# A change to a kernel

A Trainium2 kernel in Tile. Each change is traced through the code before it is run; then its result is given, and at the end why.

## The kernel

This version passes the check below. Parts that the changes do not touch are left out, as marked.

~~~python
from contextlib import ExitStack
import concourse.bass as bass
import concourse.tile as tile
from concourse import bass_isa, mybir
from concourse.masks import make_identity
from concourse._compat import with_exitstack
F32 = mybir.dt.float32
F32R = mybir.dt.float32r
BF16 = mybir.dt.bfloat16
I32 = mybir.dt.int32
I8 = mybir.dt.int8
I16 = mybir.dt.int16
# ... lines 13 to 17 left out
P = 128
R = 128
TAIL = 64
TILES = 4
# ... lines 22 to 52 left out
):
    nc = tc.nc
    N, D = x_in.shape
    H, _, O = w2.shape
    NC = -(-N // R)
    NF = D // P
    O1 = O + 1
    last_rows = N - (NC - 1) * R
    assert last_rows <= TAIL and TAIL + last_rows <= R
    def rows(c):
        return min(R, N - c * R)
    def move(engine, dst, src):
        if dst.shape[0] == last_rows:
            cut = last_rows // 16 * 16
            engine.dma_start(dst[:cut], src[:cut])
            return engine.dma_start(dst[cut:], src[cut:])
        return engine.dma_start(dst, src)
    sizes = [4, 4, 4, 4, 3, 3]
    assert sum(sizes) == NC
# ... lines 72 to 76 left out
    EARLY = NC // 2
    WG = KMAX * R
    def width(cs):
        return min(N, (cs[-1] + 1) * R) - cs[0] * R
# ... lines 81 to 83 left out
    dram = ctx.enter_context(tc.tile_pool(name="dram", bufs=1, space=DRAM))
# ... lines 85 to 139 left out
    corners = [
        (slice(0, last_rows), slice(0, HALF)),
        (slice(TAIL, TAIL + last_rows), slice(HALF, D)),
# ... lines 143 to 159 left out
    def norm(xc, n, scalar=False):
# ... lines 161 to 165 left out
        nc.scalar.activation(rs[:n], mv[:n, 1:2], AF.Sqrt, bias=eps[:n], scale=1.0)
        nc.vector.reciprocal(rs[:n], rs[:n])
        hn = common.tile([P, D], F32, name="hn", tag="t", bufs=3)
        if scalar:
# ... lines 170 to 173 left out
            nc.scalar.activation(hn[:n], xc[:n], AF.Relu, bias=shift[:n], scale=rs[:n])
# ... lines 175 to 308 left out
    assert NC % 2 == 0
# ... lines 310 to 322 left out
    def matmuls(acc, parts, weight, k, m):
        q = 2 if m < NC - 1 else 1
        for i in range(q):
            nc.tensor.matmul(
                acc[:R],
                weight[:, k * R : (k + 1) * R],
# ... lines 329 to 332 left out
    def aggregate(weight_of, parts, before, after, lead=2, ahead=()):
        units = [(g, m) for g in range(len(spans)) for m in range(NC)]
        weight, loaded, acc = {}, {}, {}
        def make(i):
            g, m = units[i]
            weight[i] = weight_of(m, spans[g])
        def multiply(i):
            g, m = units[i]
# ... lines 341 to 344 left out
            for k, c in enumerate(cs):
                matmuls(acc[c], parts[m], weight[i], k, m)
            del weight[i]
# ... lines 348 to 358 left out
        staged(len(units), (0, make), (lead, multiply))
        for c in spans[-1]:
            after(c, acc.pop(c), loaded.pop(c))
    x1 = dram.tile([N, D], F32, name="x1")
    x2 = dram.tile([N, D], F32, name="x2")
    x3 = dram.tile([N, D], F32, name="x3")
    s3 = dram.tile([N, D], F32, name="s3")
    rT = dram.tile([H, NC * R], F32, name="rT")
    with ExitStack() as ring_ctx:
# ... lines 368 to 392 left out
        with tc.tile_pool(name="l0", bufs=2) as wk, ExitStack() as ctx_l0:
            units = [(g, m) for g in range(len(groups)) for m in range(NC)]
            tiles, acc, sums, xs = {}, {}, {}, {}
            pairs, by_rows = {}, {}
            def load0(i):
                g, m = units[i]
# ... lines 399 to 405 left out
                wide = min(gw + P - R, N - c0)
# ... lines 407 to 414 left out
            def fenced(stage):
                def fn(i):
                    with ExitStack() as behind:
# ... lines 418 to 420 left out
                        for ins in (*fences.values(), *early):
                            behind.enter_context(tc.issue_after(ins))
                        stage(i)
                return fn
            def count0(i):
                g, m = units[i]
# ... lines 427 to 473 left out
            def sign0(i):
                g, m = units[i]
                n, gw = rows(m), width(groups[g])
                ar, cum, two = tiles[i]
                nc.scalar.activation(
# ... lines 479 to 482 left out
                    scale=-1.0,
# ... lines 484 to 486 left out
            def multiply0(i):
                g, m = units[i]
# ... lines 489 to 533 left out
            def invert_late(i):
                g, m = units[i]
                if g < len(groups) - 1 and m == NC - 3:
                    invert0(g)
            def evict_late(i):
                g, m = units[i]
                if g < len(groups) - 1 and m == NC - 1:
                    evict0(i)
            def evict0(i):
                g = units[i][0]
                nrm = sums.pop(g)
                for k, c in enumerate(groups[g]):
# ... lines 546 to 556 left out
                    else:
                        ins = nc.scalar.activation(r[:n], po[:n], AF.Relu, scale=nrm[:n, k])
                        fences["act"] = ins.ins
                    eng = nc.gpsimd if g < len(groups) - 1 else nc.vector
                    eng.tensor_tensor(xc[:n], xc[:n], r[:n], ALU.add)
                    sums1[c] = xc
            def save0(i):
                g, m = units[i]
# ... lines 565 to 580 left out
            fusion = Fusion(ctx_l0.enter_context(tc.tile_pool(name="fusion", bufs=1)))
            pieces_at = {}
            def at(i, fn, *args):
                pieces_at.setdefault(i, []).append((fn, args))
            for i in range(2):
                first_unit = (1 + 2 * i) * NC
                at(first_unit - 10, fusion.load, i)
                steps = [(fusion.turn, i, f) for f in range(NF) if i]
                steps += [(fusion.multiply, i, f, k) for f in range(NF) for k in range(NF)]
                for g, own in enumerate((steps[: len(steps) // 2], steps[len(steps) // 2 :])):
                    for n, step in enumerate(own):
                        at(first_unit + g * NC + 2 + n * (NC - 5) // len(own), *step)
                for k in range(NF):
                    at(first_unit + (4 if i else -4) + k, fusion.add, i, k)
            at(5 * NC + 2, fusion.close)
            def fuse0(i):
                for fn, args in pieces_at.pop(i, ()):
                    with ExitStack() as behind:
                        if "dve" in fences:
                            behind.enter_context(tc.issue_after(fences["dve"]))
                        fn(*args)
            first = [first_dense(lag, fn) for lag, fn in dense(x_in, product0, rows_of=paired)]
            staged(
                len(units),
# ... lines 605 to 615 left out
            assert not pieces_at
# ... lines 617 to 621 left out
        wk = ring_ctx.enter_context(tc.tile_pool(name="l1", bufs=1, side="right"))
# ... lines 623 to 648 left out
        nc.vector.tensor_scalar(last, last, float(N), 0.5, op0=ALU.add, op1=ALU.mult)
# ... lines 650 to 666 left out
        def turn(c):
            g, k = where[c]
            own = slice(k * R, k * R + P)
# ... lines 670 to 672 left out
                )
            ends = wk.tile([P, P], I16, name="ends", bufs=4)
            with tc.issue_after(loads[min(c + 4, NC - 1)]):
                nc.sync.dma_start(ends, packed[g][NC * R // 2 - P :, own], transpose=True)
            turned[c] = ends
        def finish(c):
            g, k = where[c]
            ends = turned.pop(c)
            nc.vector.tensor_copy(
                vT[g][:, k, (NC - 2) * R : NC * R].rearrange("p (e r) -> p e r", e=2),
                ends[:, P - R :].bitcast(mybir.dt.uint8).rearrange("p (r e) -> p e r", e=2),
            )
            nc.vector.memset(vT[g][:, k, N:], 1)
            if c == NC - 1:
                move(nc.sync, vT[g][TAIL : TAIL + last_rows, k, :], vT[g][:last_rows, k, :])
        def product1(c, xc, hT, size):
            n = rows(c)
            pn = ps.tile([P, D], F32, name="nb_ps", tag="ps")
            any_product(c, pn, hT, wn, size)
            h1[c] = halves(ring, pn, c)
            po = ps.tile([P, D], F32, name="line_ps", tag="ps")
            any_product(c, po, hT, wl, size)
            y = common.tile([P, D], F32, name="y", tag="t", bufs=3)
            for own in corners if c == NC - 1 else [(slice(0, n), slice(0, D))]:
                nc.vector.tensor_tensor(y[own], po[own], bl[own], ALU.add)
                nc.vector.scalar_tensor_tensor(
                    y[own], y[own], SLOPE1, y[own], op0=ALU.mult, op1=ALU.max
                )
                nc.gpsimd.tensor_tensor(xc[own], xc[own], y[own], ALU.add)
                move(nc.scalar, x1[c * R : c * R + n, own[1]], xc[own])
        def save_last(c):
            if c < len(groups[-1]):
                save1(groups[-1][c])
        staged(NC, *stages1, done=len(AHEAD))
        w2s = weights.tile([P, NF, H, O], F32, name="w2s", tag="w")
        for f in range(NF):
            nc.sync.dma_start(w2s[:, f], w2[:, f * P : (f + 1) * P, :].rearrange("h p o -> p h o"))
        def weight1(m, cs):
            kt = wk.tile([R, WG], F32R, name="kt", bufs=5)
            nc.vector.scalar_tensor_tensor(
                by_chunk(kt, cs),
                lastr[:, cs[0] * R : (cs[-1] + 1) * R].rearrange("p (c r) -> p c r", r=R),
                index[:R, m : m + 1],
                pattern(m, cs),
                op0=ALU.is_ge,
                op1=ALU.mult,
            )
            return kt
        def after1(c, acc, xc):
            n = rows(c)
            y = common.tile([P, D], F32, name="y", tag="t", bufs=3)
            nc.vector.scalar_tensor_tensor(
                y[:n], acc[:n], rcnt[:n, c : c + 1], bn[:n], op0=ALU.mult, op1=ALU.add
            )
            nc.vector.scalar_tensor_tensor(
                y[:n], y[:n], SLOPE1, y[:n], op0=ALU.mult, op1=ALU.max
            )
            eng = nc.vector if c in spans[-1] else nc.gpsimd
            eng.tensor_tensor(xc[:n], xc[:n], y[:n], ALU.add)
            sums1[c] = xc
            if c not in spans[-1]:
                save2(c)
        wmax = const.tile([P, 2], F32, name="wmax")
        def before1(c):
            if c == 2 * KMAX:
                for i, op in enumerate((ALU.max, ALU.min)):
                    nc.vector.tensor_reduce(
                        wmax[:, i : i + 1], w2s.rearrange("p f h o -> p (f h o)"), AX.X, op
                    )
            return load_x(x1, c)
        stages2 = dense(
            x2,
            lambda *args: product2(*args),
            False,
            [(3, lambda c: save_last2(c)), (4, lambda c: sums2(c)), (6, lambda c: rows2(c))],
            scalar=True,
        )
        ahead = [(m, emit_step, step, NC, stages2) for step, m in enumerate(AHEAD)]
        aggregate(weight1, h1, before1, after1, lead=4, ahead=ahead)
    BY_SIDE = [m for m in range(NC - 1) if m % 5 != 2]
# ... lines 753 to 759 stand in the diff
    assert all((hi - lo) % 4 == 0 for _, lo, hi in units)
    middle = [units[u][0] for u in range(2, len(units) - 2)]
    def in_tails(u, m):
        return m == NC - 1 and units[u][0] in middle
    steps = [
        (u, m)
        for u in range(len(units))
        for m in ((NC - 1, *range(NC - 1)) if 1 < u < len(units) - 1 else range(NC))
    ]
    def by_side(u, m):
        return 1 < u < len(units) - 1 and m in BY_SIDE
    whd = dram.tile([N, D], F32, name="whd")
    avT = dram.tile([D, N], F32, name="avT")
    sumT = dram.tile([NS, N], F32, name="sumT")
    late = ctx.enter_context(tc.tile_pool(name="late", bufs=1))
    f12 = late.tile([P, NC, 2 * H], F32, name="f12")
    nc.gpsimd.memset(f12, 0.0)
    er = late.tile([R, NC, H], F32, name="er")
    at_ctx = ctx.enter_context(ExitStack())
    at = at_ctx.enter_context(tc.tile_pool(name="att", bufs=1, reuse_waits="tile"))
    ef = at.tile([R, NC, H], F32, name="ef")
    ec = at.tile([R, NC, H], F32, name="ec")
    eb = at.tile([R, NC, H], F32, name="eb")
    parts = at.tile([R, NC * H * 8 + S], BF16, name="parts")
    nc.gpsimd.memset(parts, 0.0)
    parts_of = parts[:, : NC * H * 8].rearrange("p (m h k) -> p m h k", h=H, k=8)
    parts2 = at.tile([R, len(BY_SIDE), 2, H, 3], BF16, name="parts2")
    nc.gpsimd.memset(parts2, 0.0)
    one6 = at.tile([R, S], F32, name="one6")
    nc.gpsimd.memset(one6, 0.0)
    nc.gpsimd.memset(one6[:, 6:7], 1.0)
    row, weight, wh, whs, acc, sides, made, scaled = {}, {}, {}, {}, {}, {}, [], {}
    def load_row1(h, lo, hi):
        if lo == 0:
            row[h] = at.tile([R, N], F32, name="rb", bufs=2)
        src = rT[h : h + 1, lo:hi]
        nc.sync.dma_start(
            row[h][:, lo:hi],
            bass.AP(tensor=src.tensor, offset=src.offset, ap=[[0, R], [1, hi - lo]]),
        )
    LINES = len(middle) * last_rows
    assert LINES <= P
    def lines_of(h):
        i = middle.index(h)
        return slice(i * last_rows, (i + 1) * last_rows)
    def load_tails():
        g, k = where[NC - 1]
        for i, h in enumerate(middle):
            own = lines_of(h)
            src = rT[h : h + 1, :N]
            nc.sync.dma_start(
                tails_row[own],
                bass.AP(tensor=src.tensor, offset=src.offset, ap=[[0, last_rows], [1, N]]),
            )
            nc.sync.dma_start(tails_v[own], vT[g][:last_rows, k, :N])
            nc.sync.dma_start(tails_f[own, :1], f12[:last_rows, NC - 1, H + h : H + h + 1])
            nc.sync.dma_start(
                tails_w[own, i, :O], whd[(NC - 1) * R :, h * O : (h + 1) * O]
            )
            nc.sync.dma_start(tails_w[own, i, O:], one6[:last_rows])
    def exp_tails():
        f = tails_f[:LINES]
        nc.scalar.activation(f[:, 1:2], f[:, :1], AF.Exp)
        nc.scalar.activation(f[:, 2:3], f[:, :1], AF.Exp, scale=SLOPE2 - 1.0)
        nc.scalar.activation(tails_w[:LINES], tails_w[:LINES], AF.Copy, scale=f[:, 1:2])
    def make_tails():
        nc.vector.scalar_tensor_tensor(
            tails_row[:LINES],
            tails_row[:LINES],
            tails_f[:LINES, 2:3],
            tails_v[:LINES],
            op0=ALU.max,
            op1=ALU.mult,
        )
    GROUP = 3
    def load_wh(s):
        u = steps[s][0]
        h = units[u][0]
        t = at.tile([R, GROUP, O], F32, name="wh", bufs=3)
        ms = [m for v, m in steps[s : s + GROUP] if v == u and not in_tails(u, m)]
        full = [m for m in ms if m < NC - 1]
        k = len(full)
        for j, m in enumerate(sorted(ms)):
            wh[u, m] = t[:, j]
        if k:
            src = whd[full[0] * R : (full[0] + k) * R, h * O : (h + 1) * O]
            nc.sync.dma_start(t[:, :k], src.rearrange("(k p) o -> p k o", p=R))
        if k < len(ms):
            src = whd[(NC - 1) * R :, h * O : (h + 1) * O]
            nc.sync.dma_start(t[:last_rows, k], src)
    def scale(s):
        u, m = steps[s]
        h, q = units[u][0], rows(m)
        if in_tails(u, m):
            whs[s] = tails_w[:LINES, middle.index(h)]
            return
        t = at.tile([R, O + S], F32, name="whs", bufs=4)
        by = ef[:q, m, h : h + 1]
        ins = nc.scalar.activation(t[:q, :O], wh.pop((u, m))[:q], AF.Copy, scale=by)
        if not by_side(u, m):
            ins = nc.scalar.activation(t[:q, O:], one6[:q], AF.Copy, scale=by)
        scaled[s] = ins.ins
        whs[s] = t[:q]
    def make(s):
        u, m = steps[s]
        h, lo, hi = units[u]
        q = rows(m)
        g, k = where[m]
        if in_tails(u, m):
# ... lines 869 to 875 stand in the diff
            ec[:q, m, h : h + 1],
            vT[g][:q, k, lo:hi],
            op0=ALU.max,
            op1=ALU.mult,
        )
        weight[s] = t[:q]
        made.append(ins.ins)
    def compare(s):
        u, m = steps[s]
        h, lo, hi = units[u]
        q = rows(m)
        if by_side(u, m):
            b = at.tile([R, N], BF16, name="b", bufs=2)
            nc.scalar.activation(
                b[:q, : hi - lo],
                weight[s][:, : hi - lo],
                AF.Sigmoid,
                bias=eb[:q, m, h : h + 1],
                scale=STEEP,
            )
            sides[s] = b
    l2p = ctx.enter_context(ExitStack())
    pp = l2p.enter_context(tc.tile_pool(name="l2p", bufs=2, side="right", reuse_waits="tile"))
    arows = weights.tile([P, NF, D], F32, name="arows", tag="w")
    ar = [load_row(None, a, None, into=arows[:, i]) for i, a in enumerate((a1, a2))]
    products, firsts = {}, {}
    def product2(c, xc, hT, n):
        po = ps.tile([P, D], F32, name="wh_ps", tag="ps")
        any_product(c, po, hT, w2s.rearrange("p f h o -> p f (h o)"), n)
        wh = pp.tile([R, D], F32, name="wh", bufs=3)
        if c == NC - 1:
            for own in corners:
                nc.scalar.copy(wh[:n, own[1]], po[own])
        else:
            nc.scalar.copy(wh[:n], po[:n])
        move(nc.sync, whd[c * R : c * R + n, :], wh[:n])
        for i in range(2):
            t = products[c, i] = pp.tile([R, H, O], F32, name="wh_a", bufs=4)
            eng = nc.gpsimd if i else nc.vector
            ins = eng.tensor_tensor(
                t[:n].rearrange("p h o -> p (h o)"), wh[:n], ar[i][:n], ALU.mult
            )
            if i == 0:
                firsts[c] = ins.ins
            else:
                nc.gpsimd.tensor_tensor(
                    t[:n, :, : O // 2], t[:n, :, : O // 2], t[:n, :, O // 2 :], ALU.add
                )
    def sums2(c):
        n = rows(c)
        f = small.tile([P, 2, H], F32, name="f")
        with tc.issue_after(firsts[min(c + 1, NC - 1)]):
            for i in range(2):
                t = products.pop((c, i))
                nc.vector.tensor_reduce(f[:n, i, :], t[:n, :, : O // (1 + i)], AX.X, ALU.add)
        nc.vector.tensor_scalar(
            f12[:n, c, :],
            f[:n].rearrange("p i h -> p (i h)"),
            F_MAX + 1.0,
            -F_MAX - 1.0,
            op0=ALU.min,
            op1=ALU.max,
        )
# ... lines 939 to 947 stand in the diff
        nc.scalar.activation(ef[:, cs], f12[:R, cs, H:], AF.Exp)
        nc.scalar.activation(ec[:, cs], f12[:R, cs, H:], AF.Exp, scale=SLOPE2 - 1.0)
    def split(first, end):
        cs = slice(first, end)
        nc.scalar.mul(eb[:, cs], ec[:, cs], -STEEP * ABOVE)
        rest = common.tile([P, D], F32, name="rest", tag="t", bufs=3)
        rest = rest[:R, : (end - first) * H].rearrange("p (m h) -> p m h", h=H)
        for i in range(2):
            e = ef[:, cs]
            if i:
                nc.vector.tensor_tensor(rest, ec[:, cs], e, ALU.mult)
                e = rest
            for k in range(3):
                part = parts_of[:, cs, :, 3 * i + k]
                nc.scalar.copy(part, e)
                if k < 2:
                    nc.vector.tensor_tensor(rest, e, part, ALU.subtract)
                    e = rest
        for i, heads in enumerate((slice(1, H), slice(1, H - 1))):
            kinds = sorted({m % 5 for m in BY_SIDE})
            for r in kinds:
                ms = [m for m in BY_SIDE if m % 5 == r and first <= m < end]
                src = parts_of[:, ms[0] : ms[-1] + 1 : 5, heads, 3:6]
                at_i = [BY_SIDE.index(m) for m in ms]
                assert at_i == list(range(at_i[0], at_i[-1] + 1, len(kinds)))
# ... lines 973 to 979 stand in the diff
            if c == end - 1:
                exps_nodes(slice(first, end))
            for n in range(2):
                if first <= first + 2 * (c - end + 1) + n < end and c >= end - 1:
                    row2(first + 2 * (c - end + 1) + n)
        if c == EARLY - 1:
            exps2(slice(0, EARLY))
        if c == EARLY + 1:
            load_row1(*units[0])
            split(0, EARLY)
        if c == LATE:
# ... lines 991 to 997 stand in the diff
            save2(spans[-1][c])
    staged(NC, *stages2, done=len(AHEAD))
    l2p.close()
    tails_ctx = ctx.enter_context(ExitStack())
    tails = tails_ctx.enter_context(
        tc.tile_pool(name="tails", bufs=1, side="right", reuse_waits="tile")
    )
    tails_row = tails.tile([P, N], F32, name="tails_row")
    tails_v = tails.tile([P, N], mybir.dt.uint8, name="tails_v")
    tails_w = tails.tile([P, len(middle), O + S], F32, name="tails_w")
    nc.gpsimd.memset(tails_w, 0.0)
    tails_f = tails.tile([P, 3], F32, name="tails_f")
    kept3, l3_weights = {}, []
    def load3(c):
        n, cols = rows(c), slice(c * R, c * R + rows(c))
        aT = e3.tile([P, NF, R], F32, name="aT")
        sT = e3.tile([NS, R], F32, name="sT")
        at_cols = [0]
        if c == NC - 1:
            nc.gpsimd.memset(aT, 0.0)
            nc.gpsimd.memset(sT, 1.0)
            at_cols.append(TAIL)
        for j in at_cols:
            nc.sync.dma_start(
                aT[:, :, j : j + n], avT[:, cols].rearrange("(k p) n -> p k n", p=P)
            )
            nc.sync.dma_start(sT[:, j : j + n], sumT[:, cols])
        kept3[c] = load_x(x2, c, twice=True), aT, sT
    def turn3(c):
        xc, aT, sT = kept3[c]
        pr = ps.tile([P, 2, H], F32, name="sums_ps", tag="ps")
        nc.tensor.matmul(pr[:R], sT, mix[:NS], start=True, stop=True)
        pt = ps.tile([P, H, O], F32, name="av_ps", tag="ps")
        flat = pt.rearrange("p h o -> p (h o)")
        for k in range(NF):
            nc.tensor.transpose(flat[:R, k * P : (k + 1) * P], aT[:, k, :], ident)
        rs = e3.tile([R, H, 1], F32, name="rs")
        nc.vector.tensor_tensor(rs[:, :, 0], er[:, c], pr[:R, 0], ALU.mult)
        nc.vector.tensor_tensor(rs[:, :, 0], rs[:, :, 0], pr[:R, 1], ALU.add)
        nc.vector.tensor_scalar(rs[:, :, 0], rs[:, :, 0], TINY, None, op0=ALU.max)
        nc.vector.reciprocal(rs[:, :, 0], rs[:, :, 0])
        y = e3.tile([R, H, O], F32, name="y3")
        nc.vector.tensor_tensor(y, pt[:R], rs.to_broadcast([R, H, O]), ALU.mult)
        kept3[c] = xc, y.rearrange("p h o -> p (h o)")
    def elu3(c):
        xc, y = kept3[c]
        z = e3.tile([R, D], F32, name="z3")
        nc.gpsimd.tensor_scalar(z, y, 0.0, None, op0=ALU.min)
        nc.vector.scalar_tensor_tensor(xc[:R], y, 0.0, xc[:R], op0=ALU.max, op1=ALU.add)
        th = e3.tile([R, D], F32, name="th3", bufs=1)
        nc.scalar.activation(th, z, AF.Tanh, scale=0.5)
        nc.scalar.activation(z, z, AF.Exp)
        nc.vector.scalar_tensor_tensor(z, z, 1.0, th, op0=ALU.add, op1=ALU.mult)
        nc.vector.tensor_tensor(xc[:R], xc[:R], z, ALU.add)
        kept3[c] = xc
    def save3(c):
        n = rows(c)
        move(nc.scalar, x3[c * R : c * R + n, :], kept3[c][0][:n])
    def normalize3(c):
        kept3[c] = kept3[c], norm(kept3[c], R)
    def transpose3(c):
        kept3[c] = kept3[c][0], relu_T(kept3[c][1], R)
    def pieces(w):
        k = -(-w // 512)
        cuts = [round(i * w / k) for i in range(k + 1)]
        return list(zip(cuts, cuts[1:]))
    def sizes_of(u):
        _, lo, hi = units[u]
        return (hi - lo) // 2, (hi - lo) // 4
    def four(out, size, operands, s):
        for p, (a, b) in zip(out, pieces(size)):
            for j, (lhsT, rhs, part) in enumerate(operands):
                nc.tensor.matmul(
                    p[j * S : (j + 1) * S, : b - a],
                    lhsT,
                    rhs[:, part * size + a : part * size + b],
                    start=(s % NC == 0),
                    stop=(s % NC == NC - 1),
                )
    def multiply(s):
        u, m = steps[s]
        half, quarter = sizes_of(u)
        if s % NC == 0:
            acc[u] = [
                [ps.tile([P, 512], F32, name=name, tag="ps") for _ in pieces(w)]
                for name, w in (("av", half), ("sums", quarter))
            ]
        t, w = weight.pop(s), whs.pop(s)
        cols = [w[:, a : a + S] for a in range(0, O + S, S)]
        four(acc[u][0], half, [(cols[j % 2], t, j // 2) for j in range(4)], s)
        if not by_side(u, m):
            four(acc[u][1], quarter, [(cols[2], t, j) for j in range(4)], s)
    def multiply_sides(s):
        if s in sides:
            u, m = steps[s]
            h, q = units[u][0], rows(m)
            b = sides.pop(s)[:q]
            at_col = (m * H + h) * 8
            w = parts[:q, at_col : at_col + S]
            four(acc[u][1], sizes_of(u)[1], [(w, b, j) for j in range(4)], s)
    def evict(u, which):
        h, lo, hi = units[u]
        size = sizes_of(u)[which]
        dst, height, step = (sumT, 7, S) if which else (avT, O, O)
        for p, (a, b) in zip(acc[u][which], pieces(size)):
            tag, bufs = ("x", XBUFS) if (lo, hi) == (0, N) and which == 0 else ("t", 3)
            t = common.tile([P, D], F32, name="out", tag=tag, bufs=bufs)
            nc.scalar.copy(t[:, : b - a], p[:, : b - a])
            for j in range(P // step):
                nc.sync.dma_start(
                    dst[h * height : (h + 1) * height, lo + j * size + a : lo + j * size + b],
                    t[j * step : j * step + height, : b - a],
                )
    fourths = [0, cut // 2, cut, (cut + N) // 2, N]
    counted, masks = [], {}
    def pieces_of(j):
        return pieces(fourths[j + 1] - fourths[j])
    def mask(i, j):
        m = BY_SIDE[i]
        q = rows(m)
        g, k = where[m]
# ... lines 1119 to 1125 stand in the diff
        nc.scalar.copy(t[:q, :n], vT[g][:q, k, own])
    def count_neighbors(i):
        m = BY_SIDE[i]
        q = rows(m)
        if i == 0:
            counted.extend(
                ps.tile([P, 512], F32, name="adj_sums", tag="ps") for _ in pieces_of(0)
            )
        for n, p in enumerate(counted):
            for j in range(4):
                a, b = pieces_of(j)[n]
                nc.tensor.matmul(
                    p[j * S : j * S + 3 * H, : b - a],
                    parts2[:q, i, j // 2].rearrange("p h k -> p (h k)"),
                    masks[i, j][:q, a:b],
                    start=(i == 0),
                    stop=(i == len(BY_SIDE) - 1),
                )
        if i < len(BY_SIDE) - 1:
            return
        for n, p in enumerate(counted):
            t = common.tile([P, D], F32, name="out", tag="t", bufs=3)
            for j in range(4):
                a, b = pieces_of(j)[n]
                own = slice(j * S, j * S + 3 * H)
                nc.scalar.copy(t[own, : b - a], p[own, : b - a])
                nc.sync.dma_start(
                    sumT[7 * H :, fourths[j] + a : fourths[j] + b], t[own, : b - a]
                )
    def spread_nodes():
        nc.sync.dma_start(er[TAIL : TAIL + last_rows, NC - 1], er[:last_rows, NC - 1])
    def load_l3_weights():
        for i, name in enumerate(("wfs", "wfn")):
            l3_weights.append(load_weight(weights, fused[i], name, tag="w"))
# ... lines 1160 to 1172 stand in the diff
    behind(30, spread_nodes)
    for u in range(2, len(units)):
        if units[u][1] == 0:
            behind(max(1, u - 1) * NC + 2, load_row1, units[u][0], 0, N)
    for u in range(len(units)):
        behind((u + 1) * NC - 1, evict, u, 0)
        behind(min((u + 1) * NC, len(steps) - 1), evict, u, 1)
    for i in range(len(BY_SIDE)):
        first = 1 + 39 * i // 16
        for j in range(4):
            behind(first + j // 2, mask, i, j)
        behind(first + 2, count_neighbors, i)
    for at_step, fn, c in (
        (16, load3, 0),
        (15, load3, 1),
        (9, turn3, 0),
        (8, load3, 2),
        (8, elu3, 0),
        (6, normalize3, 0),
        (6, save3, 0),
        (6, turn3, 1),
        (5, load3, 3),
        (2, transpose3, 0),
        (2, turn3, 2),
        (1, load3, 4),
    ):
        behind(len(steps) - at_step, fn, c)
    for s in range(len(steps)):
        if s == (len(units) - 3) * NC + 1:
            tails_ctx.close()
            e3_ctx = ctx.enter_context(ExitStack())
            e3 = e3_ctx.enter_context(
                tc.tile_pool(name="e3", bufs=2, side="right", reuse_waits="tile")
            )
        if s + 6 < len(steps) and (s + 6) % NC % GROUP == 0:
# ... lines 1208 to 1214 stand in the diff
        multiply_sides(s - 1)
        for fn, args in plan.pop(s, ()):
            if fn in (load_l3_weights, spread_nodes, split):
                with tc.issue_after(made[s]):
                    fn(*args)
            elif fn is mask:
                with tc.issue_after(scaled[s + 2]), tc.issue_after(made[s]):
                    fn(*args)
            else:
                fn(*args)
    assert not plan
    at_ctx.close()
    with ExitStack() as stack:
        margin = stack.enter_context(tc.tile_pool(name="margin", bufs=1))
        margin.tile([P, 112], F32, name="margin")
        ring = stack.enter_context(tc.tile_pool(name="ring3", bufs=NC - 1, reuse_waits="tile"))
        b3 = ring.tile([P, D], F32, name="b3", bufs=1)
        nc.sync.dma_start(
            b3, bass.AP(tensor=bias3.tensor, offset=bias3.offset, ap=[[0, P], [1, D]])
        )
        h3 = {}
        wself, wnb = l3_weights
        def nb3(c):
            pn = ps.tile([P, D], F32, name="nb3_ps", tag="ps")
            any_product(c, pn, kept3[c][1], wnb, R)
            h3[c] = halves(ring, pn, c)
        def self3(c):
            n = rows(c)
            po = ps.tile([P, D], F32, name="self_ps", tag="ps")
            any_product(c, po, kept3.pop(c)[1], wself, R)
            y = common.tile([P, D], F32, name="y", tag="t", bufs=3)
            for own in corners if c == NC - 1 else [(slice(0, n), slice(0, D))]:
                ins = nc.vector.tensor_tensor(y[own], po[own], b3[own], ALU.add)
                move(nc.scalar, s3[c * R : c * R + n, own[1]], y[own])
            return ins.ins
        def do(fn, c):
            if c < NC:
                fn(c)
        elu3(1)
        normalize3(1)
        save3(1)
        elu3(2)
        for c in range(NC):
            nb3(c)
            if c:
                do(transpose3, c + 1)
            do(turn3, c + 3)
            do(normalize3, c + 2)
            do(save3, c + 2)
            do(elu3, c + 3)
            do(load3, c + 5)
            final = self3(c)
            if c == 0:
                transpose3(1)
        e3_ctx.close()
        wk = stack.enter_context(
            tc.tile_pool(name="l3", bufs=2, side="right", reuse_waits="tile")
        )
        def weight3(m, cs):
            kt = wk.tile([R, WG], F32R, name="kt3", bufs=3)
            nc.vector.tensor_copy(by_chunk(kt, cs), pattern(m, cs))
            return kt
        def judge():
            bad = const.tile([P, 7], F32, name="bad")
            nc.gpsimd.memset(squares[TAIL:, NC - 1], 0.0)
            nc.vector.tensor_reduce(
                bad[:, 0:1], squares.rearrange("p c g -> p (c g)"), AX.X, ALU.add
            )
            nc.vector.tensor_reduce(bad[:, 1:2], deg, AX.X, ALU.add)
            nc.vector.tensor_tensor(bad[:, 0:1], bad[:, 0:1], bad[:, 1:2], ALU.subtract)
            nc.vector.tensor_reduce(bad[:, 2:3], deg, AX.X, ALU.min)
            nc.vector.tensor_scalar(bad[:, 2:3], bad[:, 2:3], 0.5, None, op0=ALU.is_lt)
            for i, (op, over, sign) in enumerate(((ALU.max, ALU.is_gt, 1), (ALU.min, ALU.is_lt, -1))):
                f = bad[:, 3 + i : 4 + i]
                nc.vector.tensor_reduce(f, f12.rearrange("p c h -> p (c h)"), AX.X, op)
                nc.vector.tensor_scalar(f, f, sign * F_MAX, None, op0=over)
                nc.vector.tensor_scalar(
                    bad[:, 5 + i : 6 + i], wmax[:, i : i + 1], sign * W_MAX, None, op0=over
                )
            nc.vector.tensor_reduce(bad[:, 1:2], bad[:, 2:], AX.X, ALU.max)
# ... lines 1295 to 1297 left out
            nc.vector.tensor_scalar(
                differ[:, 0:1], pv[:1, 0:1], float(N - P * NC), None, op0=ALU.not_equal
# ... lines 1300 to 1342 left out
):
    nc = tc.nc
    N, D = x_in.shape
    H, _, O = w2.shape
    NC = -(-N // P)
    GW = 512
    NF = D // P
    JPG = GW // P
    def rows(c):
        return min(P, N - c * P)
    groups = [
        (g * GW, min(GW, N - g * GW), list(range(g * JPG, min(NC, (g + 1) * JPG))))
        for g in range(-(-N // GW))
# ... lines 1356 to 1373 left out
    vT = [xpool.tile([P, len(cs), N], I8, name=f"vT{g}") for g, (_, _, cs) in enumerate(groups)]
# ... lines 1375 to 1382 left out
    def norm_relu(c, dst):
# ... lines 1384 to 1389 left out
        nc.scalar.activation(sd[:n], mv[:n, 1:2], AF.Sqrt, bias=eps[:n], scale=1.0)
# ... lines 1391 to 1418 left out
    with tc.tile_pool(name="l0c", bufs=1) as cp, tc.tile_pool(name="l0w", bufs=2) as wk, tc.tile_pool(
        name="l0acc", bufs=1, space=PSUM
    ) as pacc, tc.tile_pool(name="l0ps", bufs=2, space=PSUM) as ps:
        w0s = load_weight(cp, w0, "w0s")
        for g, (g0, gw, cs) in enumerate(groups):
            sup = [pacc.tile([P, GW], F32, name=f"sup{f}") for f in range(NF)]
            part = wk.tile([P, GW], F32, name="part")
            for m in range(NC):
# ... lines 1427 to 1445 left out
                mask = wk.tile([P, GW], BF16, name="mask")
                nc.vector.tensor_scalar(mask[:n, :gw], a[:n, :gw], 0.0, None, op0=ALU.is_gt)
                cum = wk.tile([P, GW], F32, name="cum")
                nc.vector.tensor_tensor_scan(
                    cum[:n, :gw],
                    mask[:n, :gw],
                    mask[:n, :gw],
# ... lines 1453 to 1461 left out
                nc.vector.scalar_tensor_tensor(
                    v[:n, :gw], mask[:n, :gw], PRESENT - ABSENT, v[:n, :gw], op0=ALU.mult, op1=ALU.add
# ... lines 1464 to 1479 left out
            for j, c in enumerate(cs):
# ... lines 1481 to 1497 left out
                nc.scalar.activation(r[:k], po[:k], AF.Relu, scale=nrm[:k])
# ... lines 1499 to 1506 left out
    def aggregate(wk, pacc, g, level, after=None):
# ... lines 1508 to 1533 left out
    with tc.tile_pool(name="l1c", bufs=1) as cp, tc.tile_pool(name="l1w", bufs=2) as wk, tc.tile_pool(
        name="l1acc", bufs=1, space=PSUM
    ) as pacc, tc.tile_pool(name="l1ps", bufs=2, space=PSUM) as ps:
# ... lines 1537 to 1573 left out
    with tc.tile_pool(name="l2c", bufs=1) as cp:
# ... lines 1575 to 1584 left out
        with tc.tile_pool(name="l2p", bufs=1) as pp, tc.tile_pool(name="l2pw", bufs=2) as wk, tc.tile_pool(
# ... lines 1586 to 1636 left out
        NPC = 2
# ... lines 1638 to 1640 left out
        with tc.tile_pool(name="l2w", bufs=1) as wk, tc.tile_pool(
            name="l2acc", bufs=2, space=PSUM
        ) as pacc, tc.tile_pool(name="l2ps", bufs=4, space=PSUM) as ps:
            def width(cs):
                return min(N, (cs[-1] + 1) * P) - cs[0] * P
# ... lines 1646 to 1690 left out
            def pieces(w):
                cut = -(-(-(-w // P)) // NPC) * P
                return [(p, p * cut, min(w, (p + 1) * cut)) for p in range(NPC)]
            def weigh_step(item, ab, bb, acc, m):
# ... lines 1695 to 1697 left out
                nc.scalar.activation(t[:n, :w], bb[:n, :w], AF.Identity, bias=f2s[:n, m, hd : hd + 1], scale=1.0)
# ... lines 1699 to 1713 left out
            def finish(item, acc):
# ... lines 1715 to 1740 left out
                for k, q, n in runs(cs):
                    s = slice(k, k + q)
# ... lines 1743 to 1748 left out
                    nc.scalar.activation(th[:n, s], e[:n, s], AF.Tanh, scale=0.5)
# ... lines 1750 to 1782 left out
    with tc.tile_pool(name="l3h", bufs=1) as hp3, tc.tile_pool(name="l3c", bufs=1) as cp, tc.tile_pool(
        name="l3w", bufs=1
    ) as wk, tc.tile_pool(name="l3acc", bufs=1, space=PSUM) as pacc, tc.tile_pool(
        name="l3ps", bufs=1, space=PSUM
    ) as ps:
# ... lines 1788 to 1798 left out
        for g, (g0, gw, cs) in enumerate(groups):
            agg = aggregate(wk, pacc, g, PRESENT)
            aggT = mean(wk, ps, agg, g, rdeg)
            for j, c in enumerate(cs):
# ... lines 1803 to 1808 left out
                ):
# ... lines 1810 to 1820 left out
                    for o in range(NF):
                        nc.scalar.activation(
                            t[:, o, :k], pf[:, o, :k], AF.Identity, bias=b[:, o : o + 1], scale=1.0
# ... lines 1824 to 1840 left out
def kernel_body(tc: tile.TileContext, *args: bass.AP):
    nc = tc.nc
    with tc.tile_pool(name="verdict", bufs=1) as pool:
# ... lines 1844 to 1854 left out
def kernel(**inputs):
# ... lines 1856 to 1868 left out
    args.append(nc.dram_tensor("out_x", shape, F32, kind="ExternalOutput").ap())
# ... lines 1870 to 1873 left out
~~~

## The check

Each version is built for the chip and then run in the instruction-level simulator with its race detector on. The run must end, and the outputs must be finite and agree with the reference within bounds. A version can fail by a data race, a semaphore race, a deadlock, NaN or inf, wrong values, a read of memory that it has not written, or a refusal by the build. The simulator fills memory that was never written with NaN and refuses most reads of bytes that still belong to an earlier tile. Tile gives a tile its slot at its first write; tiles of one tag take their slots in the order in which the code first writes them, while other ready work may be reordered; a deadlock over slots is found when the kernel is built.

## Change 1, to the kernel above

~~~diff
--- before.py
+++ after.py
@@ -753,7 +753,8 @@
     STEEP = 2.0**62
     ABOVE = 1.0 + 2.0**-21
     S = 32
-    cut = EARLY * R // 8 * 8
+    cut = N // 2 // 8 * 8
+    assert cut <= EARLY * R and 2 * cut <= N
     units = [(h, 0, N) for h in range(H)]
     units[-1:] = [(H - 1, 0, cut), (H - 1, cut, N)]
     units[:1] = [(0, 0, cut), (0, cut, N)]
@@ -869,7 +870,12 @@
             weight[s] = tails_row[:LINES]
             made.append(made[-1])
             return
-        t = at.tile([R, N], F32, name="t2", bufs=TILES)
+        if u == 0 and m % 2:
+            t = weight[s - 1, cut]
+        else:
+            t = at.tile([R, N], F32, name="t2", bufs=TILES)
+            if u == 0:
+                weight[s, cut] = t[:, cut:]
         ins = nc.vector.scalar_tensor_tensor(
             t[:q, : hi - lo],
             row[h][:q, lo:hi],
@@ -939,9 +945,10 @@
     def row2(c):
         pf = ps.tile([P, R], F32, name="f_ps", tag="ps")
         nc.tensor.transpose(pf[:H], er[:, c], ident[:R, :R])
-        r = at.tile([H, R], F32, name="row", bufs=2)
+        r = at.tile([H, R], F32, name="row", bufs=4)
         nc.scalar.copy(r, pf[:H])
-        nc.scalar.dma_start(rT[:, c * R : (c + 1) * R], r)
+        eng = nc.scalar if c < EARLY else nc.sync
+        eng.dma_start(rT[:, c * R : (c + 1) * R], r)
     def exps_nodes(cs):
         nc.scalar.activation(er[:, cs], f12[:R, cs, :H], AF.Exp, scale=1.0 - SLOPE2)
     def exps2(cs):
@@ -973,7 +980,7 @@
                 nc.scalar.copy(
                     parts2[:, at_i[0] : at_i[-1] + 1 : len(kinds), i, heads], src
                 )
-    LATE = NC - 5
+    LATE = EARLY + 1
     early_rows = [(0, EARLY // 2 + 1), (EARLY // 2 + 1, EARLY)]
     def rows2(c):
         for first, end in early_rows:
@@ -991,7 +998,8 @@
             load_wh(0)
             load_wh(GROUP)
         if LATE < c <= LATE + 3:
-            scale(len(made))
+            scale(len(whs))
+        if LATE < c <= LATE + 2 * TILES:
             make(len(made))
     def save_last2(c):
         if c < len(spans[-1]):
@@ -1119,7 +1127,7 @@
         own = slice(fourths[j], fourths[j + 1])
         n = own.stop - own.start
         if j == 3 and m >= EARLY:
-            t = masks[i, j] = tails.tile([P, fourths[1]], BF16, name="mask", bufs=2)
+            t = masks[i, j] = tails.tile([P, N - fourths[3]], BF16, name="mask", bufs=2)
             nc.vector.tensor_copy(t[:q, :n], vT[g][:q, k, own])
             return
         t = masks[i, j] = common.tile([P, D], F32, name="x", bufs=XBUFS).bitcast(BF16)
@@ -1160,13 +1168,13 @@
     plan = {}
     def behind(s, fn, *args):
         plan.setdefault(s, []).append((fn, args))
-    behind(4, exps_nodes, slice(EARLY, NC))
-    behind(4, exps2, slice(EARLY, NC))
+    behind(6, exps_nodes, slice(EARLY, NC))
+    behind(6, exps2, slice(EARLY, NC))
     for c in range(EARLY, NC):
-        behind(4 + (c - EARLY) // 2, row2, c)
-    behind(10, load_row1, *units[1])
-    behind(9, split, EARLY, NC)
-    behind(12, load_tails)
+        behind(6 + (c - EARLY) // 2, row2, c)
+    behind(12, load_row1, *units[1])
+    behind(11, split, EARLY, NC)
+    behind(14, load_tails)
     behind(30, exp_tails)
     behind(36, make_tails)
     behind(30, load_l3_weights)
@@ -1208,7 +1216,8 @@
             load_wh(s + 6)
         if s + 3 < len(steps):
             scale(s + 3)
-            make(s + 3)
+        while len(made) <= min(s + (6 if len(made) < NC else 3), len(steps) - 1):
+            make(len(made))
         if s + 1 < len(steps):
             compare(s + 1)
         multiply(s)
~~~

### Trace

**Step 1. Hunks in order.**
1. `cut` goes from `EARLY * R // 8 * 8` to `N // 2 // 8 * 8`, with an assert. Touches `units`, `fourths`, matmul widths, and DRAM columns of `rT`, `avT`, `sumT`.
2. `make`: for `u == 0`, an odd `m` takes the upper part of the previous step's tile, kept under `weight[s - 1, cut]`. Tag `t2`, TILES = 4.
3. `row2`: tag `row` goes from 2 to 4 buffers; chunks from EARLY on are stored from `nc.sync`.
4. `LATE` goes from `NC - 5` to `EARLY + 1`.
5. `rows2`: `scale(len(whs))` for three values of `c`, and `make(len(made))` for `2 * TILES` values.
6. `mask`: the `tails` tile width becomes `N - fourths[3]`.
7. Plan: late `exps_nodes`, `exps2` and `row2` move from 4 to 6; `load_row1(*units[1])` 10 to 12, `split` 9 to 11, `load_tails` 12 to 14.
8. Main loop: `make(s + 3)` becomes a `while` that runs up to `s + 6` while `len(made) < NC`, afterwards `s + 3`.

**Step 2. Sizes.** `sizes` sums to 22, so NC = 22 and EARLY = 11. N and H are not printed. N lies between 2689 and 2752 by `last_rows <= TAIL`. The old assert that every unit is a multiple of 4, with old cut 1408, makes N a multiple of 4. As a sample value, N = 2708 gives last_rows = 20. The steps below on scheduling need only NC = 22.

**Step 3. `cut`.** With the sample N, 2708 // 2 = 1354 and cut = 1352. The assert holds: 1352 <= 1408 and 2704 <= 2708. Units are 1352 and 1356 wide, both multiples of 4. Halves are 676 and 678, quarters 338 and 339. `pieces` gives two pieces and one, all under 512 columns, so each stays within one PSUM bank. The tile count per unit is unchanged (2 + 1). An odd quarter of 339 starts a bf16 operand at 678 bytes; the Trainium skill's SBUF page asks only for a multiple of the element size. This closes.

**Step 4. Masks.** `fourths` = [0, 676, 1352, 2030, 2708], differences 676, 676, 678, 678. The `j == 3` tile now has 678 columns and takes n = 678; the old expression would give 676. The other masks have 2 * D bf16 columns. D is not printed, but the old widths reached 704 there, so 678 fits. Closed by `N - fourths[3]`.

**Step 5. Are row values present for unit 0?** `load_row1(*units[0])` at c = 12 reads `rT[0, 0:1352]`. `row2(0..10)` covers columns 0 to 1407, and these calls come from `rows2` at c = 5 to 7 (chunks 0 to 5) and c = 10 to 12 (6 to 10). At c = 12 the `early_rows` loop stands first in `rows2`: the second range has end 11, so c = 12 yields first + 4 = 10 for n = 0, and `row2(10)` precedes `load_row1`. Chunk 10 ends at 1408 > 1352. Closes.

**Step 6. Unit 1's row.** Late `row2(c)` sits at 6 + (c - 11) // 2; c = 21 gives 11. The load of columns 1352 onward is at 12. `split(EARLY, NC)` at 11 follows `exps2` at 6. Extra `row` slots cost 2 * R * 4 = 1024 bytes per partition; no total can be formed. Two storing engines write disjoint columns of `rT`, and Tile puts the waits. Closes.

**Step 7. Shared tiles.** Step 0 writes `t[:, :1352]` and registers `t[:, 1352:]`, 1356 wide. Step 1 writes 1352 columns there. The halves are disjoint. Eight early makes occupy 4 tiles: (0,1), (2,3), (4,5), (6,7). `make(8)` needs tile (0,1) free, which takes multiplies 0 and 1.

**Step 8. Early calls.** LATE = 12. Scales run at c = 13, 14, 15 for steps 0 to 2. Makes run at c = 13 to 20 for steps 0 to 7. They read `ec` chunks 0 to 7, written by `exps2(slice(0, EARLY))` at c = 10. Good. After the dense stages `len(made)` = 8 and `len(whs)` = 3, so `scale(s + 3)` continues at 3.

**Step 9. Main loop by hand.** The condition is `len(made) <= s + 6`.
- s = 0: 8 <= 6 false. s = 1: 8 <= 7 false.
- s = 2: 8 <= 8, `make(8)`; multiplies 0 and 1 are already written, so the slot frees.
- s = 3: `make(9)`. s = 4: `make(10)`, after multiply 3.
- s = 5: 11 <= 11, `make(11)`.
- s = 6: `make(12)`.
- s = 15: `make(21)`; then 22 <= s + 3 first at s = 19.
No slot cycle appears.

**Step 10. Does `make(11)` have its operands?** `steps[11]` is (0, 11), since u = 0 uses `range(NC)`. The instruction takes `ec[:q, m, h : h + 1]` with m = 11 as its scalar. Writers of `ec` are `exps2(slice(0, EARLY))`, covering chunks 0 to 10, and `exps2(slice(EARLY, NC))`, covering 11 to 21. The latter is registered by `behind(6, exps2, slice(EARLY, NC))`. Plan entries run at the end of iteration s, after `multiply(s)` and `multiply_sides(s - 1)`. So that write is traced at the end of s = 6, while `make(11)` is traced in s = 5 and `make(12)` earlier in s = 6. Could another write cover it? `ec` gets no memset; the memsets are for `f12`, `parts`, `parts2` and `one6`. `split` only reads `ec`. Could Tile move the write ahead? It orders accesses by the traced program, so the later `exps2` becomes a write after read and waits for `make(11)`. In the old code `make(11)` was at s = 8 and `exps2` at 4, which was safe.

**Step 11. What the read meets.** Bytes of `ec` for chunk 11 in the `at` pool were never written under that name. They hold either the NaN fill or an earlier pool's data. Both are the refused read. The same applies to chunk 12.

**Step 12. Remaining reads.** `scale(11)` runs at s = 8 and reads `ef[:, 11]`, written at 6. `compare` uses `eb` only for u > 1, long after `split` at 11. `load_tails` at 14 needs `f12` and `whd`, complete by then. No other fault is found.

**Step 13. Weighing.** Geometry, slots and row loads close. One fault is certain on every schedule: `make(11)` and `make(12)` read `ec` chunks 11 and 12 before `exps2(slice(EARLY, NC))` writes them. The forecast is a refused read of unwritten or stale bytes, with NaN as the less likely label.

Verdict before the run: it reads memory that it has not written, or goes out of bounds (chance of passing: 4 in 100).

### Result

The version read memory that it had not written, or went out of bounds.

~~~text
RuntimeError: Attempt to read data for sbuf tensor ec_5941 (id: 1140) accessed memory that's potentially conflicting with
  - bn_3504 (line 133, id: 732)
~~~

## Trying a fix

Step 10 found this fault: `make(11)` in s = 5 and `make(12)` in s = 6 precede `behind(6, exps2, slice(EARLY, NC))`. The refused `ec_5941` (id 1140) is that `ec`; `bn_3504` (id 732) is the earlier tile whose bytes it meets. A repair must write chunks 11 to 21 by the end of s = 4.

~~~diff
--- before.py
+++ after.py
@@ -1169,6 +1169,6 @@
     def behind(s, fn, *args):
         plan.setdefault(s, []).append((fn, args))
-    behind(6, exps_nodes, slice(EARLY, NC))
-    behind(6, exps2, slice(EARLY, NC))
+    behind(4, exps_nodes, slice(EARLY, NC))
+    behind(4, exps2, slice(EARLY, NC))
     for c in range(EARLY, NC):
         behind(6 + (c - EARLY) // 2, row2, c)
~~~

With both calls at the end of s = 4, `make(11)` in s = 5 is the first reader of late `ec`, and `make(10)` in s = 4 still needs only chunk 10. `f12` is complete before the loop, and `row2` at 6, `split` at 11 and `scale(11)` at s = 8 come later. No space is added. The remaining risk is a slot cycle or a second unwritten read hidden behind the first; counting the four `t2` slots shows none. Chance of passing: 88 in 100.

The patched version passed the check.

The run confirms that both late `exps` calls at 4 suffice; the patched version was not run on a chip. It cures the fault and gives up only their move to 6. "A repair must write chunks 11 to 21 by the end of s = 4" is too strong: a smaller makes-ahead bound could delay the reader instead. No run moved `exps2` alone back to 4; `make(11)` does not read `er`, which `exps_nodes` writes.

## Why change 1 failed

The deciding rule comes from the traced order and the stated check: Tile does not order a read behind a write that the code emits after it, and most reads of bytes that still belong to an earlier tile are refused. Before the change `make(s + 3)` put `make(11)` at s = 8, four iterations after `exps2` at 4.

A chip would be harmed: for chunks 11 and 12 of unit 0 the `ALU.max` operand would be leftover SBUF data, giving wrong attention weights (not run).

The trace in hindsight. The forecast was right, and step 10 decided it. Step 9's count holds: 8 makes before the loop, then steps 8 to 11 at s = 2 to 5. Step 11 left two possibilities, NaN fill or an earlier pool's data; the message settles it as an earlier tile's bytes. Steps 3 and 4 used a sample N = 2708, since N is not printed, and step 4 reasoned D's room from the old width of 704. The patched version keeps the new `cut`, shared `t2` tiles, four `row` buffers, mask width and the bound `s + 6`, so those doubts are settled for the check. One sentence of step 3 names the wrong operand: the quarter of 339 belongs to unit 1 and to the last unit, `by_side` holds only for `1 < u < len(units) - 1`, and the moving operand of both units is the F32 tile `t`, so with the sample N its offset is 1356 bytes. A bf16 operand does start at 678 bytes, but in `count_neighbors`, where `pieces_of(2)` and `pieces_of(3)` cut the 678 mask columns at 339. The conclusion on alignment stands.

To carry over. When a change runs a consumer further ahead in a hand-scheduled loop, recount the first iteration that reads each late-filled chunk of every operand, and compare it with the planned iteration of the writer, including whether planned calls come before or after the reader within one iteration.
